# A change to a kernel

A Trainium2 kernel in raw Bass. Each change is traced through the code before it is run; then its result is given, and at the end why.

## The inputs

From the reference program:

~~~python
kernel_name = 'mk_adaln_ffn_d2_seqx_r4_fa6ca3'
~~~

The reference program's inputs, by name, type and shape:

~~~text
x: float32 [4, 512, 512]
cond_2048: float32 [4, 512]
L0_cond_W_ih: float32 [512, 1536]
L0_cond_W_hh: float32 [512, 1536]
L0_cond_b_ih: float32 [1536]
L0_cond_b_hh: float32 [1536]
L0_ffn_weight: float32 [512, 512]
L0_ffn_lora_A: float32 [8, 16, 512]
L0_ffn_lora_B: float32 [8, 512, 16]
L0_ffn_router_w: float32 [8, 512]
L1_ffn_gate_w: float32 [8, 512]
L1_ffn_gate_b: float32 [8]
L1_ffn_w1: float32 [8, 1024, 512]
L1_ffn_b1: float32 [8, 1024]
L1_ffn_w2: float32 [8, 512, 512]
L1_ffn_b2: float32 [8, 512]
~~~

## The kernel

This version passes the check below. Parts that the changes do not touch are left out, as marked.

~~~python
import numpy as np
import concourse.bass as bass
from concourse import mybir
from contextlib import ExitStack
F32 = mybir.dt.float32
F16 = mybir.dt.float16
I32 = mybir.dt.int32
U32 = mybir.dt.uint32
AX = mybir.AxisListType.X
ACT = mybir.ActivationFunctionType
ALU = mybir.AluOpType
B, T, D = 4, 512, 512
P = 128
K = D // P
TB = 64
NB = T // TB
N = B * TB
G3 = 3 * K
E = 8
RANK = 16
HALF = (K * 2 * D + K * D) // 2
UPW = K * 2 * D
WIDTH = 1024
PER = 5
CUTS = tuple(HALF * i // PER for i in range(PER + 1))
GIB = G3 * N
LORA_SCALE = 32.0 / RANK
GROUP = 3
AS, WS = 16.0, 64.0
PS = AS * WS
FT = P
FB = T // FT
# ... lines 33 to 42 stand in the diff
HELD_AT = (NT - HELD) * P
def ring(f):
    return LAST_RING if f == FB - 1 else 2
def loads(f, j):
    if f < FB - 1:
        return f * (ODD if j % 2 else EVEN) + j // 2 + 1
    return (FB - 1) * (EVEN, ODD, 0, 0)[j % LAST_RING] + j // LAST_RING + 1
VISITS = (0, 0, 7, 6, 5, 1, 4, 3, 2)
NV = len(VISITS)
WINDOW = {1: (0, 8), 2: (8, 14), 3: (22, 14), 4: (36, 14), 5: (50, 14), 6: (64, 21), 7: (85, 21), 8: (106, 21)}
PARTS = ((0, 0), (1, 0), (0, 1))
UP = [(half, k, w, a) for half in range(2) for k in range(K) for w, a in PARTS + ((None, None),) * (k == K - 1)]
DOWN = [(k, w, a) for k in range(K) for w, a in PARTS]
UP_HALF = DOWN + [(None, None, None)]
LOW = [(k, w, a) for k in range(K) for w, a in PARTS]
GI = [(k, w, a) for k in range(K) for w, a in PARTS]
BASE = [(o, k, w, a) for o in range(K) for k in range(K) for w, a in PARTS]
SAMPLE = [(b, k, w, a) for k in range(K) for b in (0, 1) for w, a in PARTS] + \
         [(b, k, w, a) for b in (2, 3) for k in range(K) for w, a in PARTS]
BASE_CUT = {2: (0, 8), 3: (8, 16), 4: (16, 24), 5: (24, 26), 6: (26, 34), 7: (34, 38), 8: (38, 43), 9: (43, 48)}
SAMPLE_CUT = {12: (0, 6), 13: (6, 12), 14: (12, 18), 16: (18, 25), 17: (25, 30), 18: (30, 36), 19: (36, 42),
# ... lines 64 to 79 stand in the diff
EARLY_BASE = [(o, k, w, a) for o in (0, 1, 3, 2) for k in range(K) for w, a in PARTS]
EARLY_CUT = {0: (0, 3), 2: (3, 12), 3: (12, 21), 4: (21, 30), 5: (30, 34), 6: (34, 39), 7: (39, 44), 8: (44, 48)}
RW = P + E
RANKS = 96
GRID_CHAIN = 2 + K
GRID_START = (4, 26, 50, 82)
GRID_DVE = {s + at: (b, j) for b, s in enumerate(GRID_START) for j, at in enumerate((0, 1, 4, 8, 12, 16))}
GRID_ABS = {s + 2 + 4 * k: (b, k) for b, s in enumerate(GRID_START) for k in range(K)}
GRID_HAT = {s + 3 + 4 * k: (b, k) for b, s in enumerate(GRID_START) for k in range(K)}
X_LO = [s + q for s in (13, 31, 40, 56, 67, 91) for q in range(2)]
L0_AT = (10, 24, 44, 65)
L0_LO = {10: (0, 0), 11: (0, 1), 24: (1, 0), 25: (1, 1), 44: (2, 0), 45: (2, 1), 65: (3, None)}
TURN_AT = {s: (b, j) for b, at in enumerate(((67, 68, 69, 70), (74, 75, 78, 79), (86, 87, 90, 91), (101, 102, 104, 105)))
           for j, s in enumerate(at)}
GW_AT = {s + k: (b, k) for b, s in enumerate((71, 80, 92, 106)) for k in range(K)}
GW_HI, B1_AT, B2_AT, TRI_AT = 110, 109, 106, 113
OTHER = {0, 1, GW_HI + 1, B2_AT + 1, TRI_AT, *GRID_DVE, *X_LO, *L0_LO}
MOE_AT = [s for s in range(FT) if s not in OTHER][:2 * E * PER]
MOE_HI = {s - 1: c for c, s in enumerate(MOE_AT)}
MOE_LO = {s: c for c, s in enumerate(MOE_AT)}
assert len(MOE_AT) == 2 * E * PER
MOE_STORE = {MOE_AT[n * PER + PER - 1]: n for n in range(2 * E)}
MOE_LOAD = {s + (2 if n in (6, 10, 11, 12, 13) else 3): n + 2 for s, n in MOE_STORE.items() if n + 2 < 2 * E}
X_LOAD = {2: 2, 16: 3, 35: 4, 42: 5, 59: 6, 69: 7}
L0_LOAD = {3: 0, 17: 1, 38: 2, 57: 3}
GRID_LOAD = {7: 1, 39: 2, 66: 3}
GI_STORE = {19: (2, 0), 26: (2, 1), 32: (3, 0), 40: (3, 1), 45: (4, 0), 51: (4, 1), 78: (6, 0), 86: (6, 1), 96: (7, 0),
# ... lines 107 to 128 left out
def adaln_ffn_kernel(nc, x, h0, grid, w_ih, w_hh, b_ih, b_hh, w_base, lora_a, lora_b, w_router,
# ... lines 130 to 136 left out
    with ctx:
# ... lines 138 to 152 left out
        hxs = sb("hxs", [P, 2, 2, K, B, FT], F16)
        xr = sb("xr", [P, K, B, FT], F32)
        x1 = sb("x1", [P, K, B, FT], F32)
        x1s = sb("x1s", [P, 2, K, B, FT], F16)
# ... lines 157 to 269 left out
        got = [[[unit(i).bitcast(F32) for i in GOT_UNITS[b]] for b in range(B)] for _ in range(FB - 1)] + \
# ... lines 271 to 275 left out
        back = [[bank[0], bank[1], bank[2], bank_l[1]]] * 2 + [[bank_l[0], bank_l[1], bank_l[0], bank_l[1]]]
# ... lines 277 to 300 left out
        names = """
            const_in bias_in gate_bias_in h0_in bias_row_in b2_in mix_zero l0_in x_in grid_in block_in row_stored zeroed rows_zero
            setup_dve zero_set const_set warm wih_hi whh_hi b2_hi b1_mm b1_hi l0_hi wih_split whh_split b1_split b2_split l0_split moe_lo moe_hi
            bias_zero bi_sum bi_ready bias_hi bias_row h_hi h_new h_ready gates_mm now_in rz_pre n_pre rz_done n_done gru_chain h_kept
# ... lines 305 to 312 left out
        S = {n: sem(n) for n in names}
# ... lines 314 to 342 left out
        def _(sp):
# ... lines 344 to 393 left out
            for s in range(FT):
                if s in PUT:
                    sp.wait_ge(S["h_ready"], s + 1)
# ... lines 397 to 458 left out
            def load_rows(f, j):
                if f or j > 1:
                    sp.wait_ge(S["xt_mm"], f * NT + max(j - 1, 0))
                sp.dma_start(xg[j % 2], x_rows[j * P:(j + 1) * P]).then_inc(rows_in[j % 2], 16)
# ... lines 463 to 471 left out
                    sp.wait_ge(S["out_stored"], 32 * (f - 1))
                if q == 0 and f == 0:
                    sp.wait_ge(S["l0_split"], 4)
                    sp.wait_ge(S["x_split"], NB)
                sp.dma_start(sums[f][:, :, :, q * TB:(q + 1) * TB], x[2 * f + q].rearrange("p k (b t) -> p k b t", b=B)
                             ).then_inc(S["block_in"], 16)
            def store_out(f, q):
                sp.wait_ge(S["final_done"], (f + 1) * B)
                sp.dma_start(out[2 * f + q].rearrange("p k (b t) -> p k b t", b=B), sums[f][:, :, :, q * TB:(q + 1) * TB]
                             ).then_inc(S["out_stored"], 16)
            def store_last(f):
                for k in range(K):
                    sp.wait_ge(S["half_done"], (6, 6, 7, 8)[k])
                    for q in range(2):
                        sp.dma_start(out[2 * f + q, :, k].rearrange("p (b t) -> p b t", b=B),
                                     sums[f][:, k, :, q * TB:(q + 1) * TB]).then_inc(S["out_stored"], 16)
            def load_head(f, s):
                g = f + 1
                if s < 2:
                    load_block(f, s)
                if 4 <= s < 16:
                    j, n = (s - 4) // 6, (s - 4) % 6
                    if n < K:
                        load_up(f, j, n)
                    else:
                        load_down(f, j, n - K)
                if 16 <= s < 19:
# ... lines 499 to 507 stand in the diff
                if j == 0 and u < 2 and f:
                    store_out(f - 1, u)
                if j == NT - 2 and u >= 4 and g == FB - 1:
                    load_block(g, u - 4)
                if u == 0 and 1 <= j < NT - 1:
                    load_up(f, j + 1, K - 1)
                if u == 0 and j in (7, 9, 11) and g + 1 < FB:
                    gi_load(2 * g + 2, 0, (j - 7) // 2)
                if u in (1, 2) and j >= 2:
                    load_down(f, j, u - 1)
                if u == 1 and j >= 2:
                    store_y(f, j - 2)
                if u == 2 and j + 2 < NT:
                    load_rows(f, j + 2)
                if u >= 3 and j + 2 < NT:
                    load_up(f, j + 2, u - 3)
            for f in range(FB - 1):
                for s in range(20):
                    sp.wait_ge(S["h_ready"], (f + 1) * FT + s + 1)
# ... lines 527 to 533 stand in the diff
            f = FB - 1
            for b in range(B):
                sp.wait_ge(gathered[b], f * 32)
            for j in range(2):
                for n in range(K):
                    load_up(f, j, n)
                for n in range(2):
                    load_down(f, j, n)
            sp.wait_ge(S["h_ready"], FB * FT + 1)
            for j in range(2, LAST_RING):
                for n in range(K):
                    load_up(f, j, n)
                for n in range(2):
                    load_down(f, j, n)
                store_out(f - 1, j - 2)
            sp.wait_ge(S["scattered"], FB * B * 2 * 16)
            for j in range(NT):
                if 4 <= j + 2 < NT:
                    load_rows(f, j + 2)
                if j + LAST_RING < NT:
                    for n in range(K):
                        load_up(f, j + LAST_RING, n)
                if j and j + LAST_RING - 1 < NT and j + LAST_RING - 1 >= LAST_RING:
                    for n in range(2):
                        load_down(f, j + LAST_RING - 1, n)
                if 0 < j <= NT - HELD:
                    store_y(f, j - 1)
            store_last(f)
            sp.wait_ge(S["out_stored"], 16 * 2 * (FB - 1 + B))
        @block.tensor
        def _(pe):
            mm = nc.tensor.matmul
            def gru(t):
# ... lines 567 to 571 left out
                pe.wait_ge(S["h_ready"], t + 1)
# ... lines 573 to 614 left out
            def early_base(f, lo, hi):
                if lo == 0:
                    pe.wait_ge(S["none_set"], 1)
                    pe.wait_ge(S["h_kept"], f * FT + EARLY + 1)
# ... lines 619 to 626 left out
            def late_base(f):
                for o, k, w, a in BASE:
                    mm(columns(bank[o][:, :], slice(EARLY, FT)), wbase[:, w, k, o * P:(o + 1) * P],
# ... lines 630 to 661 left out
            def head(s, f):
                if s == 0:
                    pe.wait_ge(S["h_kept"], (f + 1) * FT + 1)
# ... lines 665 to 670 left out
                        pe.wait_ge(S["d_out"], f * NT + 1)
                        pe.wait_ge(S["xt_out"], f * NT)
                    else:
                        pe.wait_ge(S["gi_done"], NV * G3)
                if s == 5:
                    pe.wait_ge(S["axw_done"], f * 2 + 2)
                    for b in range(B):
                        i = nc.tensor.transpose(bank_l[0][:, b * P:(b + 1) * P], axw[:, b].rearrange("p e r -> p (e r)"),
                                                idt[:, :])
                    i.then_inc(S["axt_mm"], 1)
                if 7 <= s < 7 + K:
                    if s == 7:
                        pe.wait_ge(S["ax_lo"], f + 1)
                    lora(f, s - 7)
                if s in BASE_CUT:
                    base(f, *BASE_CUT[s])
                if s == 15:
                    for b in range(B):
                        gate(f, b)
                if s == 17:
                    sub_hi(f, 0)
                    sub_hi(f, 1)
                if s == 18:
                    rank(f)
                if s in (19, 21):
                    sub_hi(f, (s - 15) // 2)
                if s in SAMPLE_CUT:
                    sample(f, *SAMPLE_CUT[s])
                if s == 24:
                    turn_mix(f)
                if f and s in BACK_HEAD:
                    if BACK_HEAD[s] == 0:
# ... lines 703 to 711 stand in the diff
            def last_head(f):
                pe.wait_ge(S["h_kept"], (f + 1) * FT + 1)
                pe.wait_ge(S["final_done"], f * B - 1)
                low(f, 0)
                pe.wait_ge(S["final_done"], f * B)
                low(f, 1)
                late_base(f)
                for half in range(2):
                    pe.wait_ge(S["axw_done"], f * 2 + half + 1)
                    for b in (2 * half, 2 * half + 1):
                        i = nc.tensor.transpose(bank_l[half][:, b % 2 * P:(b % 2 + 1) * P],
                                                axw[:, b].rearrange("p e r -> p (e r)"), idt[:, :])
                    i.then_inc(S["axt_mm"], 1)
                pe.wait_ge(S["ax_lo"], f + 2)
                for o in range(K):
                    lora(f, o)
                sample(f, 0, 18)
                for b in range(B):
                    gate(f, b)
                sample(f, 18, 27)
                rank(f)
                sample(f, 27, 29)
                sub_hi(f, 0)
                sub_hi(f, 1)
                sample(f, 29, 40)
                sub_hi(f, 2)
                sample(f, 40, 48)
# ... lines 739 to 762 left out
            def turn_back(f, b, banks):
                pe.wait_ge(S["mix_out"], f + 1)
                pe.wait_ge(S["combined"], f * B + b + 1)
                for k in range(K):
                    r = nc.tensor.transpose(banks[b][:, k * P:(k + 1) * P], got[f][b][0][:, k * P:(k + 1) * P], idt[:, :])
                    if f < FB - 1:
                        r = mm(banks[b][:, k * P:(k + 1) * P], b2w[:, k * P:(k + 1) * P], mixt[:, b],
                               start=False, stop=True, skip_group_check=True)
                r.then_inc(S["back_mm"], 1)
            def last_end(f):
# ... lines 773 to 780 left out
                turn_back(f, 0, turned)
                turn_back(f, 1, turned)
                for k in range(1, K):
                    add_held(f, 0, k)
                turn_back(f, 2, turned)
                for k in range(2):
                    add_held(f, 1, k)
                turn_back(f, 3, turned)
# ... lines 789 to 801 left out
            def keep_busy(f, s):
                if s in IDLE_HEAD:
                    pe.wait_ge(S["slots_done"], f + 1)
                for _ in range((IDLE_HEAD if s in IDLE_HEAD else IDLE_TAIL).get(s, 0)):
                    mm(bank_l[1][:, :], id16[:, :], gm[:, 0, 0, 0], start=True, stop=True, skip_group_check=True)
# ... lines 807 to 854 left out
                    pe.wait_ge(S["final_done"], f * B)
                if u < 3:
                    up(f, h, par, u)
                if u == 2 and first and f == FB - 1:
                    turn_mix(f)
                if u == 3 and more:
                    turn_rows(f, *after(h, par))
                if u in DOWN_CUT and not first:
                    down(f, *before(h, par), u)
                if u == 5 and first:
                    up(f, *after(h, par), -1)
                    turn_y(f, h, par)
                if u == 5 and not first:
                    turn_y(f, h, par)
                    if more:
                        up(f, *after(h, par), -1)
                if u == 5 and f == FB - 1 and 2 * h + par in HELD_TURN:
                    turn_held(HELD_TURN.index(2 * h + par))
            def last_down(f, i):
                if i < 2:
                    down(f, NT // 2, 0, 3 + i)
                if i >= 5 and not late(f):
                    if i >= 7:
                        pe.wait_ge(S["final_done"], f * B + i - 6)
                    turn_back(f, i - 5, back[f])
            def blk(g, gru_on):
                f = g - 1
# ... lines 882 to 888 stand in the diff
                    head(s, f)
# ... lines 890 to 913 stand in the diff
            def turn_grid(b, j):
                pe.wait_ge(S["grid_chain"], (b + 1) * GRID_CHAIN)
                if b or j:
                    pe.wait_ge(S["gmt_out"], b * K + j)
                for a in range(2):
                    for k in range(K):
                        i = nc.tensor.transpose(half_l[0][:, a, k], gm[:, a, b, k, j * P:(j + 1) * P], id16[:, :])
                i.then_inc(S["gmt_mm"], 1)
            def gate_grid(b, k):
                pe.wait_ge(S["gmt_out"], (b + 1) * K)
                pe.wait_ge(S["l0_split"], 4)
                for n, (j, w, a) in enumerate(LOW):
                    i = mm(p_gw[:, b, k], gmt[j][:, a, k], wgs[:, w, j], start=(n == 0), stop=(n == len(LOW) - 1))
                i.then_inc(S["gw_mm"], 1)
            pe.wait_ge(S["x_split"], 1)
            for m in range(G3):
                for j in range(len(GI)):
                    if (m, j) == (0, 0):
                        pe.wait_ge(S["wih_split"], 1)
                    if (m, j) == (0, len(GI) // 2):
                        pe.wait_ge(S["wih_split"], 2)
                    if m and m % K == 0 and j == 0:
                        pe.wait_ge(S["wih_split"], m // K + 2)
                    gi_piece(0, m, j)
            pe.wait_ge(S["bias_zero"], 3)
            pe.wait_ge(S["whh_split"], 2)
            for s in range(FT):
# ... lines 941 to 962 left out
        def _(act):
# ... lines 964 to 1062 left out
                    act.wait_ge(S["b1_mm"], 1)
                    run(b1_rows[:, 0], bank_l[1][0:2 * K * E, 0:P], ACT.Copy, scale=WS).then_inc(S["b1_hi"], 1)
            def head(s, f):
                if s in (3, 17):
                    which = int(s == 17)
                    act.wait_ge(S["top_diff"], f * 2 + which + 1)
                    run(tprs[f % 2][:, which], tdf[:, :, :], ACT.Sigmoid, scale=1 / PS).then_inc(S["top_prob"], 1)
                if s == 5 and f == FB - 1:
                    for half in range(2):
                        act.wait_ge(S["axt_mm"], f + half + 1)
                        cols = slice(half * 2 * P, (half + 1) * 2 * P)
                        run(axs[:, 0, cols], bank_l[half][:, 0:2 * P], ACT.Copy, scale=LORA_SCALE / WS).then_inc(S["ax_hi"], 1)
                if s == 5 and f < FB - 1:
                    act.wait_ge(S["axt_mm"], f + 1)
                    run(axs[:, 0], bank_l[0][:, :], ACT.Copy, scale=LORA_SCALE / WS).then_inc(S["ax_hi"], 1)
                if 8 <= s < 8 + K:
                    act.wait_ge(S["x1_done"], f * K + s - 7)
                    run(x1s[:, 0, s - 8], sums[f][:, s - 8], ACT.Copy, scale=AS).then_inc(S["x1_hi"], 1)
                if s == 16:
                    x2_hi(f, 0)
                    x2_hi(f, 1)
                if s == 17:
                    x2_lo(f, 0)
                    x2_lo(f, 1)
                if s in (18, 20):
                    x2_hi(f, s // 2 - 7)
                if s in (19, 21):
# ... lines 1090 to 1096 stand in the diff
                        act.wait_ge(S["back_mm"], (f - 1) * B + 1)
                    rows_out(f, 0, 0)
            def mix_out(f):
                act.wait_ge(S["mix_mm"], f + 1)
                if f:
                    act.wait_ge(S["back_mm"], f * B)
                run(mixt[:, :, :], half_l[0][0:RANKS, 0], ACT.Copy, scale=AS if f == FB - 1 else 1.0).then_inc(S["mix_out"], 1)
            def y_held(f, i):
                act.wait_ge(S["down_mm"], f * NT + NT - HELD + i + 1)
                run(held_y[i][:, 0].rearrange("p b n -> p (b n)"), bank_down[:, :], ACT.Copy, scale=AS / PS
                    ).then_inc(S["held_hi"], 1)
            def held_out(i):
                act.wait_ge(S["held_mm"], i + 1)
                run(held_t[i], held_ps[i], ACT.Copy).then_inc(S["held_out"], 1)
            def last_end(f):
                def scaled(b):
                    act.wait_ge(gathered[b], (f + 1) * 32)
                    run(got[f][b][0], got[f][b][0], ACT.Copy, scale=kept_p[:, b, 0:1]).then_inc(S["scaled"], 1)
                scaled(0)
                scaled(1)
                scaled(2)
                y_held(f, 1)
                scaled(3)
            def x2_hi(f, b):
                act.wait_ge(S["sample_mm"], f * B + b + 1)
                run(x2s[b][:, 0], bank[b][:, :], ACT.Copy, scale=1 / WS).then_inc(S["x2_hi"], 1)
            def x2_lo(f, b):
# ... lines 1124 to 1151 left out
                    if f == FB - 1 and j == 0:
                        act.wait_ge(S["scattered"], FB * B * 2 * 16)
                        for n in (2, 3):
                            act.dma_start(xg[n % 2], x_rows[n * P:(n + 1) * P]).then_inc(rows_in[n % 2], 16)
                if u == 5:
                    if f == FB - 1 and j - 1 == NT - HELD:
                        y_held(f, 0)
                    elif not first:
                        down_out(f, *before(h, par))
                    act.wait_ge(S["yt_mm"], f * NT + j + 1)
                    run(yt, bank_yt, ACT.Copy).then_inc(S["yt_out"], 1)
                    if f == FB - 1 and j in HELD_TURN:
                        held_out(HELD_TURN.index(j))
            def end(f, i):
                if i == 1:
                    down_out(f, NT // 2, 0)
                if late(f) and i in SCALED_TAIL:
                    scaled(f, SCALED_TAIL[i])
                if not late(f) and 4 <= i < 4 + B:
                    scaled(f, i - 4)
            def scaled(f, b):
                act.wait_ge(gathered[b], (f + 1) * 32)
                run(got[f][b][0], got[f][b][0], ACT.Copy, scale=tprs[f % 2][:, 1, b, 0:1]).then_inc(S["scaled"], 1)
            def blk(g, gru_on):
                f = g - 1
                def step(s):
                    if gru_on:
# ... lines 1179 to 1204 stand in the diff
                    gates_now((g + 1) * FT, 0)
            act.wait_ge(S["warm"], 1)
            run(warm, warm, ACT.Sigmoid)
            def wih_hi(c):
                act.wait_ge(wih_in[c], 16)
                run(wih_part(wih[:, 0].rearrange("p k n -> p (k n)"), c), wih_part(wm32[0], c), ACT.Copy,
                    scale=WS).then_inc(S["wih_hi"], 1)
            def whh_hi(q):
                act.wait_ge(whh_in[q], 16)
                run(part_of(whh[:, 0].rearrange("p k n -> p (k n)"), q), part_of(wm32[1], q), ACT.Copy,
                    scale=WS).then_inc(S["whh_hi"], 1)
            x_hi(0)
            wih_hi(0)
            wih_hi(1)
            wih_hi(2)
            act.wait_ge(S["bi_ready"], 1)
            gi_out(0, 0)
            gi_out(0, 1)
            wih_hi(3)
            gi_out(0, 2)
            gi_out(0, 3)
            whh_hi(0)
            gi_out(0, 4)
            gi_out(0, 5)
            whh_hi(1)
            for m in range(6, 9):
                gi_out(0, m)
# ... lines 1232 to 1240 left out
            for s in range(FT):
                ends = s + 1 in (TB, FT)
                gru(s, None if ends else s + 1)
                prelude(s)
                if ends:
                    act.wait_ge(S["gi_done"], 6 * G3 if s + 1 == TB else NV * G3)
                    gates_now(s + 1, (s + 1) % FT)
# ... lines 1248 to 1251 left out
        def _(dve):
            V = nc.vector
            tt_, ts_, stt_ = V.tensor_tensor, V.tensor_scalar, V.scalar_tensor_tensor
            def gru(t):
# ... lines 1256 to 1280 left out
                tt_(hs_lo, hh[:, :, 1], early_hi, ALU.subtract).then_inc(S["h_ready"], 1)
# ... lines 1282 to 1324 left out
            def prelude(s):
# ... lines 1326 to 1332 left out
                if s == 0:
                    dve.wait_ge(S["bias_in"], 16 * 3)
                    step(ts_(b1s[:, :, 1], b1s[:, :, 1], 1.0, None, ALU.add))
                    step(ts_(bg[:, :], bg[:, :], PS, None, ALU.mult))
# ... lines 1337 to 1339 left out
                if s == TRI_AT:
                    dve.wait_ge(S["const_set"], 1)
                    step(V.tensor_tensor_scan(tri[:, :], ones[:, :], idt[:, :], 0.0, ALU.mult, ALU.add))
                    step(tt_(tri[:, :], tri[:, :], idt[:, :], ALU.subtract))
# ... lines 1344 to 1365 left out
                    dve.wait_ge(S["low_mm"], f * 2 + 2)
                    V.tensor_copy(lg[:, 0:2], p_low[0][:, :, P:])
                    link(V.tensor_copy(lg[:, 2:4], p_low[1][:, :, P:]))
                for b in range(B):
                    i = V.max(top[:, b], lg[:, b])
                link(i)
            def route_b():
                for b in range(B):
                    i = V.max_index(tix[:, b], top[:, b], lg[:, b])
                tt_(tdf[:, :, 0:1], top[:, :, 0:1], top[:, :, 1:2], ALU.subtract)
                tt_(tdf[:, :, 1:2], top[:, :, 1:2], top[:, :, 0:1], ALU.subtract).then_inc(S["top_diff"], 1)
                link(i)
                link(V.tensor_copy(tif[:, :, :], tix[:, :, 0:2]))
            def route_c():
                link(tt_(pick[:, :, :, :], iote[:, :].unsqueeze(1).unsqueeze(1).to_broadcast([P, B, 2, E]),
                         tif[:, :, :].unsqueeze(3).to_broadcast([P, B, 2, E]), ALU.is_equal))
            def x1_sum(f, o):
                if o == 0:
                    dve.wait_ge(S["block_in"], (f + 1) * 32)
                dve.wait_ge(S["l0_mm"], f * K + o + 1)
                stt_(sums[f][:, o].rearrange("p b t -> p (b t)"), bank[o][:, :], 1 / PS,
                     sums[f][:, o].rearrange("p b t -> p (b t)"), ALU.mult, ALU.add).then_inc(S["x1_done"], 1)
            def x1_low(f, o):
                dve.wait_ge(S["x1_hi"], f * K + o + 1)
                stt_(x1s[:, 1, o].rearrange("p b t -> p (b t)"), sums[f][:, o].rearrange("p b t -> p (b t)"), AS,
                     x1s[:, 0, o].rearrange("p b t -> p (b t)"), ALU.mult, ALU.subtract).then_inc(S["x1_lo"], 1)
            def head(s, f):
                if f and late(f - 1):
                    if s in COMBINE_HEAD:
                        combine(f - 1, COMBINE_HEAD[s])
                    if s in BACK_HEAD:
                        add_back(f - 1, BACK_HEAD[s])
                if s in (1, 15):
                    route_a(int(s == 15), f)
                if s in (2, 16):
                    route_b()
                if s == 3:
                    route_c()
                    dve.wait_ge(S["top_prob"], f * 2 + 1)
                    link(tt_(tw[:, :, :, :], pick[:, :, :, :], tprs[f % 2][:, 0].unsqueeze(3).to_broadcast([P, B, 2, E]), ALU.mult))
                    link(tt_(dense[:, :, :], tw[:, :, 0], tw[:, :, 1], ALU.add))
                if s == 4:
                    for q in range(2):
                        tt_(axw[:, 2 * q:2 * q + 2], p_low[q][:, :, 0:P].rearrange("p b (e r) -> p b e r", e=E),
                            dense[:, 2 * q:2 * q + 2].unsqueeze(3).to_broadcast([P, 2, E, RANK]), ALU.mult
                            ).then_inc(S["axw_done"], 1)
                if s == 6 and f == FB - 1:
                    for half in range(2):
                        dve.wait_ge(S["ax_hi"], f + half + 1)
                        cols = slice(half * 2 * P, (half + 1) * 2 * P)
                        stt_(axs[:, 1, cols], bank_l[half][:, 0:2 * P], LORA_SCALE / WS, axs[:, 0, cols], ALU.mult, ALU.subtract
                             ).then_inc(S["ax_lo"], 1)
                if s == 6 and f < FB - 1:
                    dve.wait_ge(S["ax_hi"], f + 1)
                    stt_(axs[:, 1], bank_l[0][:, :], LORA_SCALE / WS, axs[:, 0], ALU.mult, ALU.subtract
                         ).then_inc(S["ax_lo"], 1)
                if 7 <= s < 7 + K:
                    x1_sum(f, s - 7)
                low_at = 8 if f == FB - 1 else 11
                if low_at <= s < low_at + K:
                    x1_low(f, s - low_at)
                if s == 14 and f == FB - 1:
# ... lines 1428 to 1517 left out
            def last_end(f):
# ... lines 1519 to 1522 left out
                def add_back(b, n):
                    dve.wait_ge(S["back_mm"], f * B + b + 1)
                    if n:
                        dve.wait_ge(S["half_done"], n)
                    tt_(sums[f][:, :, b], turned[b][:, :].rearrange("p (k t) -> p k t", k=K), sums[f][:, :, b], ALU.add
                        ).then_inc(S["half_done"], 1)
# ... lines 1529 to 1535 left out
                combine(2)
                add_back(0, 0)
                y_held(1)
                add_back(1, 1)
                add_back(2, 2)
                combine(3)
                add_held(0, 3)
                add_held(1, 4)
                add_back(3, 5)
                add_held(2, 6)
                add_held(3, 7)
            def combine(f, b):
                dve.wait_ge(S["scaled"], f * B + b + 1)
                stt_(got[f][b][0], got[f][b][1], tprs[f % 2][:, 1, b, 1:2], got[f][b][0], ALU.mult, ALU.add
                     ).then_inc(S["combined"], 1)
            def add_back(f, b):
                dve.wait_ge(S["back_mm"], f * B + b + 1)
                tt_(sums[f][:, :, b], back[f][b][:, :].rearrange("p (k t) -> p k t", k=K), sums[f][:, :, b], ALU.add
                    ).then_inc(S["final_done"], 1)
            def end(f, i):
                if late(f) and i in COMBINE_TAIL:
                    combine(f, COMBINE_TAIL[i])
                if not late(f) and i >= 5:
                    add_back(f, i - 5)
                if not late(f) and 4 <= i < 4 + B:
                    combine(f, i - 4)
            def blk(g, gru_on):
                f = g - 1
# ... lines 1564 to 1589 stand in the diff
                n[0] += 1
                i.then_inc(S["setup_dve"], 1)
                dve.wait_ge(S["setup_dve"], n[0])
            def wih_lo(c):
                dve.wait_ge(S["wih_hi"], c + 1)
                stt_(wih_part(wih[:, 1].rearrange("p k n -> p (k n)"), c), wih_part(wm32[0], c), WS,
                     wih_part(wih[:, 0].rearrange("p k n -> p (k n)"), c), ALU.mult, ALU.subtract
                     ).then_inc(S["wih_split"], 1)
            def whh_lo(q):
                dve.wait_ge(S["whh_hi"], q + 1)
                stt_(part_of(whh[:, 1].rearrange("p k n -> p (k n)"), q), part_of(wm32[1], q), WS,
                     part_of(whh[:, 0].rearrange("p k n -> p (k n)"), q), ALU.mult, ALU.subtract
                     ).then_inc(S["whh_split"], 1)
            for clean in (rz, omz):
                step(V.memset(clean[:, :, :], 0.0))
            step(V.memset(hh[:, :, :], 0.0))
            for clean in (hs, hs_early):
                step(V.memset(clean[:, :, :], 0.0))
            step(V.memset(rz[:, 0:K * B, 1:GROUP - 1], 1.0))
            step(V.memset(ws_col[:, :], WS))
            x_lo(0, 0)
            x_lo(0, 1)
            for c in range(4):
                wih_lo(c)
            dve.wait_ge(S["h0_in"], 16)
            step(ts_(hh[:, :, 1:2], h_in.unsqueeze(2), AS, None, ALU.mult))
            step(V.tensor_copy(early_hi, hh[:, :, 1]))
            V.tensor_copy(hs_hi, early_hi).then_inc(S["h_hi"], 1)
            tt_(hs_lo, hh[:, :, 1], early_hi, ALU.subtract).then_inc(S["h_ready"], 1)
# ... lines 1619 to 1623 left out
            for s in range(FT):
# ... lines 1625 to 1630 left out
        def _(pool):
            Q = nc.gpsimd
            def keep(t, par, col):
                pool.wait_ge(S["h_ready"], t + 2)
                Q.tensor_copy(hxs[:, par, :, :, :, col].rearrange("p s k b -> p s (k b)"), hs_new
                              ).then_inc(S["h_kept"], 1)
            def scatter(f, n):
                b, c = n // 2, n % 2
                if n == 0:
                    pool.wait_ge(S["slots_done"], f + 1)
                    pool.wait_ge(S["xt_mm"], f * NT) if f else pool.wait_ge(S["zeroed"], 16 * NT)
                if c == 0:
                    pool.wait_ge(S["x2_lo"], f * B + b + 1)
                Q.indirect_dma_start(x_rows, bass.IndirectOffsetOnAxis(ap=slot_u[:, b, c:c + 1], axis=0),
                                     unit(7 + b), None).then_inc(S["scattered"], 16)
            def gather(f, n):
                b, c = n // 2, n % 2
                at = slot_u if f < FB - 1 else slot_c
                if n == 0:
                    for par in range(2):
                        pool.wait_ge(y_stored[par], 16 * (uses(f, ODD if par else EVEN, par) + int(f < FB - 1)))
                    pool.wait_ge(S["sample_mm"], (f + 1) * B)
                    if f == FB - 1:
                        pool.wait_ge(S["held_prob"], 1)
                        pool.wait_ge(S["out_stored"], f * 32)
                Q.indirect_dma_start(got[f][b][c], None, y_rows,
                                     bass.IndirectOffsetOnAxis(ap=at[:, b, c:c + 1], axis=0)
                                     ).then_inc(gathered[b], 16)
            def blk(g, gru_on):
                f = g - 1
                if gru_on:
                    if f:
                        pool.wait_ge(S["l0_mm"], f * 4)
# ... lines 1664 to 1681 stand in the diff
            Q.memset(warm, 0.0).then_inc(S["warm"], 1)
            Q.memset(bias_n[:, :], 0.0).then_inc(S["bias_zero"], 1)
            Q.memset(bias_to[:, :], 0.0).then_inc(S["bias_zero"], 1)
            pool.wait_ge(S["bias_zero"], 2)
            Q.memset(bias_to[:, 4:8 * B:8], AS).then_inc(S["bias_zero"], 1)
            pool.wait_ge(S["gate_bias_in"], 16 * 2)
            Q.tensor_tensor(bi[:, 0:2 * K], bi[:, 0:2 * K], bh[:, 0:2 * K], ALU.add).then_inc(S["bi_sum"], 1)
            pool.wait_ge(S["bi_sum"], 1)
            Q.tensor_scalar(bi[:, :], bi[:, :], PS, None, ALU.mult).then_inc(S["bi_ready"], 1)
            for n in ("h_kept", "d_out"):
                Q.sem_inc(S[n], 1)
            for s in y_stored:
                Q.sem_inc(s, 16)
            Q.memset(zeros, 0.0).then_inc(S["zero_set"], 1)
            Q.memset(b2w[:, :], 0.0)
            Q.memset(mix[:, :, :], 0.0).then_inc(S["mix_zero"], 1)
            Q.memset(none[:, :], 0.0).then_inc(S["none_set"], 1)
            for const, value in ((ones, 1.0), (ones_as, AS)):
                Q.memset(const[:, :], value)
            pool.wait_ge(S["const_in"], 16 * 3)
            Q.tensor_copy(iott[:, 0:E], iote[:, :])
            Q.tensor_scalar(iott[:, E:], iote[:, :], float(E), None, ALU.add)
            Q.tensor_scalar(full[:, :], iote[:, 0:K], float(P), float(P), ALU.mult, ALU.add)
            Q.tensor_scalar(own_at[:, :], iote[:, :], float(P), None, ALU.mult)
            Q.tensor_scalar(over_at[:, :], iote[:, :], -float(P), float(P * (E - 1)), ALU.mult, ALU.add
                            ).then_inc(S["const_set"], 1)
            for s in range(FT):
                keep(s, 0, s)
                if s == FT - 8:
# ... lines 1711 to 1761 left out
~~~

## The check

Each version is built for the chip and then run in the instruction-level simulator with its race detector on. The run must end, and the outputs must be finite and agree with the reference within bounds. A version can fail by a data race, a semaphore race, a deadlock, NaN or inf, wrong values, a read of memory that it has not written, or a refusal by the build. The simulator fills memory that was never written with NaN and refuses most reads of bytes that still belong to an earlier tile.

## Change 1, to the kernel above

~~~diff
--- before.py
+++ after.py
@@ -33,10 +33,10 @@
 FN = B * FT
 NT = (2 * FN + E * (P - 1)) // P
 SLOT = 6
-HEAD = 29
-TAIL = 9
+HEADS = (31, 31, 29, 29)
+TAILS = tuple(FT - n - NT * SLOT for n in HEADS)
 EVEN, ODD = (NT + 1) // 2, NT // 2
-assert NT == 15 and HEAD + NT * SLOT + TAIL == FT
+assert NT == 15 and TAILS == (7, 7, 9, 9)
 PICKED, LAST_RING = 2, 4
 HELD = 2
 HELD_TURN = (8, 10)
@@ -64,16 +64,17 @@
               20: (42, 48)}
 UP_CUT = {-1: (0, 5), 0: (5, 12), 1: (12, 19), 2: (19, 26)}
 DOWN_CUT = {3: (0, 5), 4: (5, 12)}
-SCATTER = {19: (0,), 20: (1,), 21: (2, 3), 22: (4,), 23: (5, 6), 24: (7,)}
-GATHER_EACH = {FT - TAIL + 2 + n: (n,) for n in range(2 * B - 1)}
-GATHER_PAIRS = {FT - TAIL + 2 + b: (2 * b, 2 * b + 1) for b in range(B)}
-GATHER_LATE = 2
-IDLE_HEAD = {26: 5, 27: 4}
-IDLE_TAIL = {FT - TAIL + 2: 5, **{FT - TAIL + i: 4 for i in range(5, TAIL)}}
-GOT_UNITS = ((2, 7), (5, 8), (6, 9), (11, 1))
-SCALED_TAIL, COMBINE_TAIL = {5: 0, 7: 1}, {6: 0, 8: 1}
-SCALED_HEAD, COMBINE_HEAD = {1: 2, 6: 3}, {5: 2, 20: 3}
-BACK_HEAD = {25 + b: b for b in range(B)}
+SCATTER_EACH = {19 + n: (n,) for n in range(2 * B)}
+SCATTER_PAIRS = {19: (0,), 20: (1,), 21: (2, 3), 22: (4,), 23: (5, 6), 24: (7,)}
+GATHER_EACH = {FT - 5 + n: (n,) for n in range(5)}
+GATHER_PAIRS = {FT - 7 + b: (2 * b, 2 * b + 1) for b in range(B)}
+GATHER_LATE = {0: 5, 2: 6, 4: 7}
+IDLE_HEAD = {28: 5}
+IDLE_TAIL = {FT - 5: 5, FT - 2: 4, FT - 1: 4}
+GOT_UNITS = ((2, 7), (5, 8), (6, 0), (11, 1))
+SCALED_TAIL, COMBINE_TAIL = {5: 0}, {6: 0}
+SCALED_HEAD, COMBINE_HEAD = {0: 1, 6: 2, 12: 3}, {5: 1, 20: 2, 24: 3}
+BACK_HEAD = {27 + b: b for b in range(B)}
 def late(f):
     return f < FB - 2
 EARLY = 96
@@ -499,9 +500,9 @@
                     gi_load(2 * g + 1, 1, s - 16)
                 if s == 19:
                     sp.wait_ge(S["scattered"], (f + 1) * B * 2 * 16)
-                    load_rows(f, 0)
                     if f:
                         sp.wait_ge(S["combined"], f * B)
+                    load_rows(f, 0)
                     load_rows(f, 1)
             def load_slot(f, j, u):
                 g = f + 1
@@ -527,7 +528,7 @@
                     load_head(f, s)
                 for j in range(NT):
                     for u in range(SLOT):
-                        sp.wait_ge(S["h_ready"], (f + 1) * FT + HEAD + j * SLOT + u + 1)
+                        sp.wait_ge(S["h_ready"], (f + 1) * FT + HEADS[f] + j * SLOT + u + 1)
                         load_slot(f, j, u)
                 store_y(f, NT - 2)
                 store_y(f, NT - 1)
@@ -703,9 +704,9 @@
                         pe.wait_ge(S["x2_lo"], (f + 1) * B)
                         pe.wait_ge(S["slots_done"], f + 1)
                     turn_back(f - 1, BACK_HEAD[s], back[f - 1])
-                if s == HEAD - 2:
+                if s == HEADS[f] - 2:
                     turn_rows(f, 0, 0)
-                if s == HEAD - 1:
+                if s == HEADS[f] - 1:
                     if f:
                         pe.wait_ge(S["final_done"], (f - 1) * B + 1)
                     up(f, 0, 0, -1)
@@ -882,7 +883,7 @@
                 def step(s):
                     if gru_on:
                         gru(g * FT + s)
-                for s in range(HEAD if gru_on else 0):
+                for s in range(HEADS[f] if gru_on else 0):
                     step(s)
                     if s in IDLE_HEAD and f == 0:
                         keep_busy(f, s)
@@ -890,24 +891,24 @@
                 if not gru_on:
                     last_head(f)
                 for u in range(SLOT):
-                    step(HEAD + u)
+                    step(HEADS[f] + u)
                     slot(f, 0, 0, u, first=True)
                 for it in range(ODD - 1):
                     for par in (1, 0):
                         for u in range(SLOT):
-                            step(it * 2 * SLOT + (HEAD + SLOT + (1 - par) * SLOT + u))
+                            step(it * 2 * SLOT + (HEADS[f] + SLOT + (1 - par) * SLOT + u))
                             slot(f, it + (1 - par), par, u)
                 for j in (NT - 2, NT - 1):
                     for u in range(SLOT):
-                        step(HEAD + j * SLOT + u)
+                        step(HEADS[f] + j * SLOT + u)
                         slot(f, j // 2, j % 2, u, more=j + 1 < NT)
                 if not gru_on:
                     last_end(f)
                     return
-                for i in range(TAIL):
-                    step(HEAD + NT * SLOT + i)
+                for i in range(TAILS[f]):
+                    step(HEADS[f] + NT * SLOT + i)
                     if g < FB - 1:
-                        keep_busy(f, HEAD + NT * SLOT + i)
+                        keep_busy(f, HEADS[f] + NT * SLOT + i)
                     elif i in EARLY_CUT:
                         early_base(g, *EARLY_CUT[i])
                     last_down(f, i)
@@ -1090,7 +1091,7 @@
                     x2_lo(f, (s - 15) // 2)
                 if f and s in SCALED_HEAD and late(f - 1):
                     scaled(f - 1, SCALED_HEAD[s])
-                if s == HEAD - 2:
+                if s == HEADS[f] - 2:
                     if f:
                         act.wait_ge(S["up_mm"], 2 * f * NT)
                     if f and late(f - 1):
@@ -1179,26 +1180,26 @@
                         if s + 1 == TB:
                             act.wait_ge(gi_in[1], 48 * g)
                         gru(g * FT + s, s + 1 if s + 1 < FT else None)
-                for s in range(HEAD):
+                for s in range(HEADS[f]):
                     step(s)
                     head(s, f)
                 for u in range(SLOT):
-                    step(HEAD + u)
+                    step(HEADS[f] + u)
                     slot(f, 0, 0, u, first=True)
                 for it in range(ODD - 1):
                     for par in (1, 0):
                         for u in range(SLOT):
-                            step(it * 2 * SLOT + (HEAD + SLOT + (1 - par) * SLOT + u))
+                            step(it * 2 * SLOT + (HEADS[f] + SLOT + (1 - par) * SLOT + u))
                             slot(f, it + (1 - par), par, u)
                 for j in (NT - 2, NT - 1):
                     for u in range(SLOT):
-                        step(HEAD + j * SLOT + u)
+                        step(HEADS[f] + j * SLOT + u)
                         slot(f, j // 2, j % 2, u, more=j + 1 < NT)
                 if not gru_on:
                     last_end(f)
                     return
-                for i in range(TAIL):
-                    step(HEAD + NT * SLOT + i)
+                for i in range(TAILS[f]):
+                    step(HEADS[f] + NT * SLOT + i)
                     end(f, i)
                 if gru_on and g + 1 < FB:
                     act.wait_ge(gi_in[0], 48 * g)
@@ -1564,26 +1565,26 @@
                 def step(s):
                     if gru_on:
                         gru(g * FT + s)
-                for s in range(HEAD):
+                for s in range(HEADS[f]):
                     step(s)
                     head(s, f)
                 for u in range(SLOT):
-                    step(HEAD + u)
+                    step(HEADS[f] + u)
                     slot(f, 0, 0, u)
                 for it in range(ODD - 1):
                     for par in (1, 0):
                         for u in range(SLOT):
-                            step(it * 2 * SLOT + (HEAD + SLOT + (1 - par) * SLOT + u))
+                            step(it * 2 * SLOT + (HEADS[f] + SLOT + (1 - par) * SLOT + u))
                             slot(f, it + (1 - par), par, u)
                 for j in (NT - 2, NT - 1):
                     for u in range(SLOT):
-                        step(HEAD + j * SLOT + u)
+                        step(HEADS[f] + j * SLOT + u)
                         slot(f, j // 2, j % 2, u)
                 if not gru_on:
                     last_end(f)
                     return
-                for i in range(TAIL):
-                    step(HEAD + NT * SLOT + i)
+                for i in range(TAILS[f]):
+                    step(HEADS[f] + NT * SLOT + i)
                     end(f, i)
             n = [0]
             def step(i):
@@ -1664,18 +1665,19 @@
                     else:
                         pool.wait_ge(S["gi_mm"], NV * G3)
                 gathers = GATHER_EACH if late(f) else GATHER_PAIRS
+                scatters = SCATTER_EACH if late(f) else SCATTER_PAIRS
                 for s in range(FT):
                     if gru_on:
                         keep(s + g * FT, g % 2, s)
-                    if s == min(SCATTER) - 1 and f == FB - 2:
+                    if s == 18 and f == FB - 2:
                         pool.wait_ge(S["l0_mm"], (f + 1) * K)
                         Q.memset(spare_rows[:, 0:4 * D], 0.0).then_inc(S["rows_zero"], 1)
-                    after_gru = gru_on and f > 0 and s == GATHER_LATE
-                    if gru_on and (s in SCATTER or s in gathers or after_gru):
+                    after_gru = gru_on and f > 0 and s in GATHER_LATE
+                    if gru_on and (s in scatters or s in gathers or after_gru):
                         pool.wait_ge(S["gates_mm"], 2 * (g * FT + s + 2))
                     if after_gru:
-                        gather(f - 1, 2 * B - 1)
-                    for n in SCATTER.get(s, ()):
+                        gather(f - 1, GATHER_LATE[s])
+                    for n in scatters.get(s, ()):
                         scatter(f, n)
                     for n in gathers.get(s, ()):
                         gather(f, n)
~~~

### Trace

1. Hunks in order.
- Constants: `HEAD`/`TAIL` become per-block `HEADS = (31, 31, 29, 29)` and `TAILS`.
- Tables: the scatter step table is split, `GATHER_EACH` and `GATHER_LATE` change, `IDLE_*` retimed, `GOT_UNITS[2]` goes from (6, 9) to (6, 0), and the scaled/combine/back tables move. `BACK_HEAD` goes from 25..28 to 27..30.
- SP `load_head`: the `combined` wait now precedes `load_rows(f, 0)` as well.
- SP slot loop: `h_ready` offset uses `HEADS[f]`.
- PE head: `turn_rows` and `up(..., -1)` at `HEADS[f] - 2` and `HEADS[f] - 1`.
- PE, ACT and DVE `blk`: loop bounds and step numbers use `HEADS[f]`, `TAILS[f]`.
- ACT head: `rows_out` step follows `HEADS[f] - 2`.
- Pool: `scatters` chosen by `late(f)`; late gathers 5, 6, 7 at s = 0, 2, 4.

2. Sizes. FT = 128, so FB = T // FT = 4 and FN = 512. NT = (1024 + 8·127) // 128 = 2040 // 128 = 15, and slots take 90 steps. TAILS = (128-31-90, same, 128-29-90, same) = (7, 7, 9, 9), which satisfies the assert. Step counts 31+90+7 and 29+90+9 both give 128, so no GRU step is skipped or repeated. With it = 0, par = 1, u = 0 the step is HEADS[f]+6; at it = 5, par = 0, u = 5 it is 60+HEADS[f]+12+5 = HEADS[f]+77. The j = 13 slot starts at HEADS[f]+78, so the sequence is continuous.

3. Buffer move for sample 2. Does unit 0 clash? The mapping of units to `xg` is in omitted lines. The reordered SP wait `sp.wait_ge(S["combined"], f * B)` now covers `load_rows(f, 0)`, which fits `xg[0]` being unit 0. The scatter sources are `unit(7 + b)`, units 7 to 10, so the old unit 9 would be rewritten by x2 of sample 2 before `combine` at s = 20; the new choice avoids that. The gather into the new unit comes after the block's `y_stored` waits at n == 0, and those stores depend on the rows having been turned and used. Nothing printed makes this a race.

4. Late gathers. For f = 1 (f - 1 = 0), the pool issues n = 0..4 at s = 123..127 of the earlier block, then n = 5, 6, 7 at s = 0, 2, 4. Each n occurs once. `scaled(0, 1)` at s = 0 waits `gathered[1]` ≥ 32 from n = 2, 3; sample 2 gets n = 4, 5 before its s = 6 scale; sample 3 gets 6, 7 before s = 12. Combines follow at s = 5, 20, 24, while samples scale in order 0, 1, 2, 3, so the `scaled` counts match. Two DMAs share `gathered[b]`, but the wait is for the full 32, which is all 16 increments of both.

5. SP blocking at s = 19. For f = 1 it waits `combined` ≥ 4, reached at DVE s = 24. Those steps require ACT, Pool and GRU progress. The row tiles are first turned at s = 29, so the wait can complete before their consumer needs them. Some hidden loads sit behind it, but no cycle is visible here.

6. Scatters. SCATTER_EACH covers 19..26 with n = 0..7; SCATTER_PAIRS covers 19..24 with the same eight. Each block still produces 8·16 = 128 increments, matching `(f + 1) * B * 2 * 16`. `s == 18` equals the old `min(SCATTER) - 1`.

7. `BACK_HEAD` trips. Which blocks use it? PE: `if f and s in BACK_HEAD`; DVE: `if f and late(f - 1)`. `late(f)` is f < 2, so late(0) and late(1) are true. Consumers are f = 1, for block 0, and f = 2, for block 1.

8. f = 1: `range(HEADS[1])` is 0..30. Steps 27, 28, 29, 30 run samples 0, 1, 2, 3. `back_mm` and `final_done` reach 4. `turn_rows` at 29 and `up` at 30 keep the same offset from the backs as before (27 and 28 against 25..28). This block completes.

9. f = 2: HEADS[2] = 29, so `range(HEADS[f])` is 0..28 on PE and DVE. Only s = 27 and 28 hit `BACK_HEAD`: `turn_back(1, 0)`, `turn_back(1, 1)`, and `add_back(1, 0)`, `add_back(1, 1)`. Keys 29 and 30 are never passed to `head`. Is there another place that turns samples 2 and 3 of block 1? PE `last_down` calls `turn_back(f, i - 5, back[f])` only under `not late(f)`, for its own f; DVE `end` has the same guard. During block 1's tail late(1) is true, so neither runs. The old keys 25..28 all fitted in 29 steps. Thus `final_done` stops at 4 + 2 = 6.

10. Who needs 8? The early wait `(f - 1) * B + 1` = 5 on PE at s = 28 passes. Then SP, at j = 0, u = 0 of f = 2, runs `if j == 0 and u < 2 and f: store_out(f - 1, u)`, whose first line is `sp.wait_ge(S["final_done"], (f + 1) * B)` with f = 1, that is 8. The value is 6. PE slot code also has `pe.wait_ge(S["final_done"], f * B)`, 8 for f = 2, under a condition in omitted lines.

11. Can a later increment release SP? The next `final_done` increment is DVE `add_back(2, 0)` in `end(2, 5)`, after all 15 tiles. It waits `back_mm` ≥ f·B + 1 = 9, whereas PE has given 6 and would add only four more. Meanwhile SP, stalled at j = 0, cannot issue `load_rows(2, 2)` at u = 2 nor `load_up(2, 2, n)` at u ≥ 3, so the tiles from j = 2 have no rows or weights and `end(2, 5)` cannot be reached. SP waits for DVE, DVE for PE, and PE for SP's loads. The cycle holds on every schedule.

12. Weighing. The buffer and gather moves closed on printed lines as far as those reach. The two lost steps in block 2 are certain: its head is short by two against `BACK_HEAD`. The missing sums would give wrong outputs, but the run does not get to a comparison, because the wait for 8 is never met. Forecast: a hang in the third feed-forward block.

Verdict before the run: it deadlocks (chance of passing: 4 in 100).

### Result

The version deadlocked.

~~~text
DeadlockException: Deadlock detected!
simulate(): machine quiescent with 58 timeline(s) still parked — deadlock:
  core 0 I-2332: parked on SemWait { wait: SyncWait { sync_type: semaphore, id: 201, ant_name: Some("final_done"), wait_mode: sem_ge_imm, wait_value: Some(8), wait_reg: None }, receive_overhead_ns: 0 }
  core 0 I-37689: parked on SemWait { wait: SyncWait { sync_type: semaphore, id: 201, ant_name: Some("final_done"), wait_mode: sem_ge_imm, wait_value: Some(8), wait_reg: None }, receive_overhead_ns: 29 }
~~~

## Trying a fix

Step 9 found it: `HEADS[2]` is 29, so keys 29 and 30 of `BACK_HEAD` are never reached and `final_done` stops at 6, below the 8 both parked waits name. Keys 25 to 28 fit every head; a longer head would starve `end(2, 8)` of its tail step.

~~~diff
--- before.py
+++ after.py
@@ -75,5 +75,5 @@
 SCALED_TAIL, COMBINE_TAIL = {5: 0}, {6: 0}
 SCALED_HEAD, COMBINE_HEAD = {0: 1, 6: 2, 12: 3}, {5: 1, 20: 2, 24: 3}
-BACK_HEAD = {27 + b: b for b in range(B)}
+BACK_HEAD = {25 + b: b for b in range(B)}
 def late(f):
     return f < FB - 2
~~~

Blocks 1 and 2 now each turn and add four samples, so `final_done` reaches 4 and then 8. The last combine is at step 24, before the first turn at 25, and `turn_back` still waits for `combined`, `x2_lo` and `slots_done`. The per-block heads, scatters, late gathers and unit 0 stay. The main risk is a race over unit 0 or a left-out table that the hang hid; the printed waits make that less likely. Chance of passing: 84 in 100.

The patched version passed the check.

The pass confirms that all four samples of blocks 0 and 1 are now turned and added, and that no race over unit 0 was hidden by the hang, as far as the check goes; the patched version was not run on a chip. It cures the fault without added order. One detail above needs care: `turn_back` itself waits for `mix_out` and `combined`, while the waits for `x2_lo` and `slots_done` stand in the PE's `head`, before the first `turn_back`. It gives up the two-step delay of `BACK_HEAD`, which in block 1 followed the longer head. The printed code shows no second place to mend.

## Why change 1 failed

A wait for at least a count needs increments that add up to that count and do not themselves depend on what the waiter does after the wait. The counts come from the code: `store_out` asks for four additions per block, and `not late(f)` keeps the tail from supplying the ones that a head misses. Before the change, one `HEAD` bounded every block and all four keys lay below it. A chip would hang too (not run); the Trainium skill's "Debugging Trainium Hangs" lists unsatisfiable semaphore waits as a cause.

The trace in hindsight. The forecast was right, by the real cause. Steps 9 and 10 decided it. One number is false: step 11's "would add only four more". Were the tail reached, `last_down` at i = 5 would add one, and at i = 6 `turn_back(2, 1)` waits for `combined` of 10. That needs `combine(2, 1)`, which the DVE runs in `end(2, 5)` after `add_back(2, 0)`, and `add_back(2, 0)` itself waits for `back_mm` of 9; `back_mm` would stop at 7. The cycle stands without it. Step 3 guessed that `xg[0]` is unit 0, and step 5 named hidden loads that it could not trace; step 10 noted that the PE wait's condition was left out. The patched version keeps the gather, scatter and unit moves, and its pass settles them as far as the check goes.

To carry over. When a loop bound becomes per-block, test every step-keyed table against the shortest bound of the blocks that use it, and recount the increments against the waits there.
